# A change to a kernel

A Trainium2 kernel in Tile for eight cores. Each change is traced through the code before it is run; then its result is given, and at the end why.

## The inputs

From the reference program:

~~~python
kernel_name = 'mk_hybrid_d1_jaxref_r8_b0eea7'
~~~

The reference program's inputs, by name, type and shape, before any split over the cores:

~~~text
L0_attn_a_x: bfloat16 [4, 1024, 128]
L0_attn_a_Wv: bfloat16 [128, 256]
L0_attn_a_bv: bfloat16 [256]
L0_attn_a_Wg: bfloat16 [128, 256]
L0_attn_a_bg: bfloat16 [256]
L0_attn_a_Win: bfloat16 [128, 128]
L0_attn_a_bin_: bfloat16 [128]
L0_attn_a_Wout: bfloat16 [256, 128]
L0_attn_a_bout: bfloat16 [128]
L0_attn_a_g_qq: bfloat16 [128]
L0_attn_a_b_qq: bfloat16 [128]
L0_attn_a_g_qk: bfloat16 [128]
L0_attn_a_b_qk: bfloat16 [128]
L0_attn_a_g_lq: bfloat16 [128]
L0_attn_a_b_lq: bfloat16 [128]
L0_attn_a_g_lk: bfloat16 [128]
L0_attn_a_b_lk: bfloat16 [128]
L0_attn_b_q_w: bfloat16 [16, 64, 128]
L0_attn_b_q_b: bfloat16 [16, 1, 64]
L0_attn_b_k_w: bfloat16 [16, 64, 128]
L0_attn_b_k_b: bfloat16 [16, 1, 64]
L0_attn_b_v_w: bfloat16 [16, 64, 128]
L0_attn_b_v_b: bfloat16 [16, 1, 64]
L0_attn_b_l_w: bfloat16 [128, 1024]
L0_attn_b_l_b: bfloat16 [1, 128]
L0_ffn_Wr: bfloat16 [128, 8]
L0_ffn_W1: bfloat16 [8, 128, 512]
L0_ffn_b1: bfloat16 [8, 512]
L0_ffn_W2: bfloat16 [8, 512, 128]
L0_ffn_b2: bfloat16 [8, 128]
~~~

## The kernel

This version passes the check below. Lines that stand in the diff are not repeated here, as marked.

~~~python
import numpy as np
import ml_dtypes
from concourse import mybir
import concourse.bass as bass
from concourse.libnrt import (
    PhysicalAddress,
    get_dma_mask_from_physical,
    logical_to_physical_core_id,
)
AF = mybir.ActivationFunctionType
ALU = mybir.AluOpType
AX = mybir.AxisListType
BF = mybir.dt.bfloat16
F32 = mybir.dt.float32
U32 = mybir.dt.uint32
POOL = mybir.EngineType.Pool
GROUPS = [list(range(8))]
C_ID, C_US, C_MD, C_ML, C_ONE, C_I8 = 0, 128, 256, 384, 512, 640
C_W = 648
CAP = 160.0
def input_shard_spec():
    return {
        "L0_attn_a_x": (("core_a", "core_b"), "hbm", None),
        "L0_attn_b_q_w": ("hbm", None, None),
        "L0_attn_b_q_b": ("hbm", None, None),
        "L0_attn_b_k_w": ("hbm", None, None),
        "L0_attn_b_k_b": ("hbm", None, None),
        "L0_attn_b_v_w": ("hbm", None, None),
        "L0_attn_b_v_b": ("hbm", None, None),
        "L0_attn_b_l_w": (None, "hbm"),
    }
def _const_table():
    t = np.zeros((128, C_W), np.float32)
    k = np.arange(128)[:, None]
# ... lines 35 to 42 stand in the diff
def _first_engines(mask, n):
    out = 0
    for b in range(16):
        if mask >> b & 1 and n > 0:
            out |= 1 << b
            n -= 1
    assert n == 0
    return out
def _send_pair(tc, cc, sem, moves, n_eng=16):
    for arm in tc.SwitchCoreId([POOL], n=128):
        src = arm.pa.phys
        dst = src ^ 1
        pa = PhysicalAddress.from_phys(dst)
        mask = _first_engines(get_dma_mask_from_physical(src, dst), n_eng)
        o, i = moves(src & 1)
        cc.remote_dma(o, i, remote_sem=sem, pid=pa.pnc, routing_id=arm.pa.rid, dma_engine_mask=mask)
def kernel(tc, ins, outs):
    nc = tc.nc
    I = {k.replace("L0_", ""): v for k, v in ins.items()}
    out = outs[0]
    with (
        tc.sbuf_pool(name="const", bufs=1) as cp,
# ... lines 65 to 282 stand in the diff
        for s in range(4):
            nc.vector.max(t8[:, s, :], lg3[:, s, :])
        for s in range(4):
            nc.vector.max_index(ix[:, s, :], t8[:, s, :], lg3[:, s, :])
# ... lines 287 to 293 stand in the diff
        o1 = T([128, 4, 8], BF, "o1" + nm)
        M = T([128, 4, 8], BF, "M" + nm)
        nc.vector.tensor_tensor(o1[:], i8, ixf[:, :, 0:1].to_broadcast([128, 4, 8]), op=ALU.is_equal)
        nc.vector.tensor_tensor(M[:], i8, ixf[:, :, 1:2].to_broadcast([128, 4, 8]), op=ALU.is_equal)
        nc.vector.tensor_tensor(M[:], M[:], o1[:], op=ALU.add)
# ... lines 299 to 371 stand in the diff
    nc.vector.tensor_copy(xown[:], tr3[:])
    _send_pair(tc, cc, cc.sems[2], lambda odd: (xoth[:], xown[:]))
    cc.wait_inc(cc.sems[2], 16, acquire=[xoth[:]])
    x2b = T([128, 4, 128], F32, "x2b")
    nc.gpsimd.tensor_tensor(x2b[:], x2[:], lbb[:].unsqueeze(1).to_broadcast([128, 4, 128]), op=ALU.add)
    pp_cm.__exit__(None, None, None)
# ... lines 378 to 471 stand in the diff
        r = arm.logical % 8
        if r == 0:
            cc.wait_inc(gs, 7 * 8, acquire=[gath[:]])
        else:
            src = arm.pa.phys
            dst = logical_to_physical_core_id(arm.logical - r, arm.node_id_4, trn_type="TRN2")
            pa = PhysicalAddress.from_phys(dst)
            mask = _first_engines(get_dma_mask_from_physical(src, dst), 8)
            cc.remote_dma(gath[:, r, :], x4f, remote_sem=gs, pid=pa.pnc, routing_id=arm.pa.rid, dma_engine_mask=mask)
    of = out.rearrange("b (g p s) d -> p (b g) (s d)", p=128, s=4)
    nc.scalar.dma_start(out=of[:, 0, :], in_=x4f)
    nc.sync.dma_start(out=of[:, 1:8, :], in_=gath[:, 1:8, :])
~~~

## The check

Each version is built for the chip and then run in the instruction-level simulator with its race detector on. The run must end, and the outputs must be finite and agree with the reference within bounds. A version can fail by a data race, a semaphore race, a deadlock, NaN or inf, wrong values, a read of memory that it has not written, or a refusal by the build. The simulator fills memory that was never written with NaN and refuses most reads of bytes that still belong to an earlier tile. Tile gives a tile its slot at its first write; tiles of one tag take their slots in the order in which the code first writes them, while other ready work may be reordered; a deadlock over slots is found when the kernel is built.

## Change 1, to the kernel above

~~~diff
--- before.py
+++ after.py
@@ -35,8 +35,9 @@
     m = np.arange(128)[None, :]
     t[:, C_ID:C_ID + 128] = k == m
     t[:, C_US:C_US + 128] = k < m
-    t[:, C_MD:C_MD + 128] = ((k // 32 == m // 32) & (k <= m)) / 16.0
-    t[:, C_ML:C_ML + 128] = k // 32 < m // 32
+    kt, mt = 4 * (k % 32) + k // 32, 4 * (m % 32) + m // 32
+    t[:, C_MD:C_MD + 128] = ((kt // 32 == mt // 32) & (kt <= mt)) / 16.0
+    t[:, C_ML:C_ML + 128] = kt // 32 < mt // 32
     t[:, C_ONE:C_ONE + 128] = 1.0
     t[:, C_I8:C_I8 + 8] = np.arange(8)[None, :]
     return t.astype(ml_dtypes.bfloat16)
@@ -65,218 +66,270 @@
         tc.sbuf_pool(name="work", bufs=1) as wp,
     ):
         _body(tc, nc, I, out, cp, wp)
+PE, ACT, DVE, SP = (mybir.EngineType.PE, mybir.EngineType.Activation, mybir.EngineType.DVE, mybir.EngineType.SP)
 def _body(tc, nc, I, out, cp, wp):
-    def T(shape, dt, name):
-        return wp.tile(shape, dt, name=name)
-    x = cp.tile([128, 4, 128], BF, name="x")
-    nc.sync.dma_start(out=x[:], in_=I["attn_a_x"].rearrange("o (p s) d -> p (o s) d", s=4))
-    C = cp.tile([128, C_W], BF, name="C")
-    ctab = nc.inline_tensor(_const_table(), name="ctab")
-    nc.scalar.dma_start(out=C[:], in_=ctab[:, :])
-    rows = cp.tile([20, 128], BF, name="rows")
-    def row(ap2d, r, n=1):
-        nc.gpsimd.dma_start(out=rows[r:r + n, :], in_=ap2d)
-    win = cp.tile([128, 128], BF, name="win")
-    nc.scalar.dma_start(out=win[:], in_=I["attn_a_Win"][:, :])
-    wv = cp.tile([128, 256], BF, name="wv")
-    nc.sync.dma_start(out=wv[:], in_=I["attn_a_Wv"][:, :])
-    wg = cp.tile([128, 256], BF, name="wg")
-    nc.scalar.dma_start(out=wg[:], in_=I["attn_a_Wg"][:, :])
-    bvb = cp.tile([1, 256], BF, name="bvb")
-    nc.sync.dma_start(out=bvb[0:1, :], in_=I["attn_a_bv"].rearrange("(o c) -> o c", o=1))
-    row(I["attn_a_bin_"].rearrange("(o c) -> o c", o=1), 0)
-    row(I["attn_a_bg"].rearrange("(r c) -> r c", c=128), 1, 2)
-    for r, nm in enumerate(["g_qq", "b_qq", "g_qk", "b_qk", "g_lq", "b_lq", "g_lk", "b_lk"]):
-        row(I["attn_a_" + nm].rearrange("(o c) -> o c", o=1), 3 + r)
-    row(I["attn_b_q_b"].rearrange("(a h) o p -> a (o h p)", h=2), 11, 4)
-    row(I["attn_b_k_b"].rearrange("(a h) o p -> a (o h p)", h=2), 15, 4)
-    wout = cp.tile([128, 2, 128], BF, name="wout")
-    nc.sync.dma_start(out=wout[:], in_=I["attn_a_Wout"].rearrange("(c p) d -> p c d", p=128))
-    boutb = cp.tile([128, 128], BF, name="boutb")
-    nc.sync.dma_start(out=boutb[:], in_=I["attn_a_bout"].rearrange("(o c) -> o c", o=1).to_broadcast([128, 128]))
-    wr = cp.tile([128, 8], BF, name="wr")
-    nc.sync.dma_start(out=wr[:], in_=I["ffn_Wr"][:, :])
-    b1r = cp.tile([8, 512], BF, name="b1r")
-    nc.sync.dma_start(out=b1r[:], in_=I["ffn_b1"][:, :])
-    w1 = cp.tile([128, 8, 512], BF, name="w1")
-    w2 = cp.tile([128, 8, 4, 128], BF, name="w2")
-    for q in range(4):
-        nc.sync.dma_start(out=w1[:, 2 * q:2 * q + 2, :], in_=I["ffn_W1"][2 * q:2 * q + 2].rearrange("e c h -> c e h"))
-        nc.scalar.dma_start(out=w2[:, 2 * q:2 * q + 2], in_=I["ffn_W2"][2 * q:2 * q + 2].rearrange("e (p k) c -> p e k c", k=4))
-    b2blk = cp.tile([32, 4, 128], BF, name="b2blk")
-    nc.vector.memset(b2blk[:], 0.0)
-    for s in range(4):
-        nc.sync.dma_start(out=b2blk[8 * s:8 * s + 8, s, :], in_=I["ffn_b2"][:, :])
-    aw = {}
-    for nm in ("q", "k", "v"):
-        aw[nm] = cp.tile([128, 4, 128], BF, name=f"{nm}w")
-        nc.sync.dma_start(out=aw[nm][:], in_=I[f"attn_b_{nm}_w"].rearrange("(a h) p d -> (h p) a d", h=2))
-    lw = cp.tile([128, 4, 128], BF, name="lw")
-    nc.sync.dma_start(out=lw[:], in_=I["attn_b_l_w"].rearrange("c (a k) -> c a k", k=128))
-    vbb = cp.tile([128, 512], BF, name="vbb")
-    nc.sync.dma_start(out=vbb[:], in_=I["attn_b_v_b"].rearrange("h o p -> o (h p)").to_broadcast([128, 512]))
-    lbb = cp.tile([128, 128], BF, name="lbb")
-    nc.sync.dma_start(out=lbb[:], in_=I["attn_b_l_b"][:, :].to_broadcast([128, 128]))
+    def CT(shape, name, dt=BF):
+        return cp.tile(shape, dt, name=name)
+    W = {}
+    with tc.manual_schedule():
+        nc.scalar.preload_act_table_set("natural_log_exp_and_others")
+        x = CT([128, 4, 128], "x")
+        nc.sync.dma_start(out=x[:], in_=I["attn_a_x"].rearrange("o (p s) d -> p (o s) d", s=4))
+        C = CT([128, C_W], "C")
+        ctab = nc.inline_tensor(_const_table(), name="ctab")
+        nc.sync.dma_start(out=C[:], in_=ctab[:, :])
+        win = CT([128, 128], "win")
+        nc.sync.dma_start(out=win[:], in_=I["attn_a_Win"][:, :])
+        rowa = CT([3, 128], "rowa")
+        nc.sync.dma_start(out=rowa[0:1, :], in_=I["attn_a_bin_"].rearrange("(o c) -> o c", o=1))
+        wv = CT([128, 256], "wv")
+        nc.sync.dma_start(out=wv[:], in_=I["attn_a_Wv"][:, :])
+        wg = CT([128, 256], "wg")
+        nc.sync.dma_start(out=wg[:], in_=I["attn_a_Wg"][:, :])
+        bvb = CT([1, 256], "bvb")
+        nc.sync.dma_start(out=bvb[:], in_=I["attn_a_bv"].rearrange("(o c) -> o c", o=1))
+        nc.sync.dma_start(out=rowa[1:3, :], in_=I["attn_a_bg"].rearrange("(r c) -> r c", c=128))
+        rowb = CT([8, 128], "rowb")
+        for r, nm in enumerate(["g_lk", "b_lk", "g_qq", "b_qq", "g_qk", "b_qk", "g_lq", "b_lq"]):
+            nc.gpsimd.dma_start(out=rowb[r:r + 1, :], in_=I["attn_a_" + nm].rearrange("(o c) -> o c", o=1))
+        rowc = CT([8, 128], "rowc")
+        nc.gpsimd.dma_start(out=rowc[0:4, :], in_=I["attn_b_q_b"].rearrange("(a h) o p -> a (o h p)", h=2))
+        nc.gpsimd.dma_start(out=rowc[4:8, :], in_=I["attn_b_k_b"].rearrange("(a h) o p -> a (o h p)", h=2))
+        boutb = CT([128, 128], "boutb")
+        nc.sync.dma_start(out=boutb[:], in_=I["attn_a_bout"].rearrange("(o c) -> o c", o=1).to_broadcast([128, 128]))
+        wout = CT([128, 2, 128], "wout")
+        nc.sync.dma_start(out=wout[:], in_=I["attn_a_Wout"].rearrange("(c p) d -> p c d", p=128))
+        wr = CT([128, 8], "wr")
+        nc.sync.dma_start(out=wr[:], in_=I["ffn_Wr"][:, :])
+        b1r = CT([8, 512], "b1r")
+        nc.sync.dma_start(out=b1r[:], in_=I["ffn_b1"][:, :])
+        aw = {}
+        for nm in ("q", "k", "v"):
+            aw[nm] = CT([128, 4, 128], f"{nm}w")
+            nc.sync.dma_start(out=aw[nm][:], in_=I[f"attn_b_{nm}_w"].rearrange("(a h) p d -> (h p) a d", h=2))
+        lw = CT([128, 4, 128], "lw")
+        nc.sync.dma_start(out=lw[:], in_=I["attn_b_l_w"].rearrange("c (a k) -> c a k", k=128))
+        w1 = CT([128, 8, 512], "w1")
+        w2 = CT([128, 8, 4, 128], "w2")
+        for q in range(4):
+            nc.sync.dma_start(out=w1[:, 2 * q:2 * q + 2, :], in_=I["ffn_W1"][2 * q:2 * q + 2].rearrange("e c h -> c e h"))
+            nc.sync.dma_start(out=w2[:, 2 * q:2 * q + 2], in_=I["ffn_W2"][2 * q:2 * q + 2].rearrange("e (p k) c -> p e k c", k=4))
+        b2blk = CT([32, 4, 128], "b2blk")
+        nc.gpsimd.memset(b2blk[:], 0.0)
+        for s in range(4):
+            nc.sync.dma_start(out=b2blk[8 * s:8 * s + 8, s, :], in_=I["ffn_b2"][:, :])
+        vbb = CT([128, 512], "vbb")
+        nc.sync.dma_start(out=vbb[:], in_=I["attn_b_v_b"].rearrange("h o p -> o (h p)").to_broadcast([128, 512]))
+        lbb = CT([128, 128], "lbb")
+        nc.sync.dma_start(out=lbb[:], in_=I["attn_b_l_b"][:, :].to_broadcast([128, 128]))
+        kvrecv = CT([128, 256], "kvrecv")
+        kvdump = CT([128, 256], "kvdump")
+        cntr = [CT([128, 8], f"cntr{i}", F32) for i in range(2)]
+        cntd = [CT([128, 8], f"cntd{i}", F32) for i in range(2)]
+        xoth = CT([128, 512], "xoth")
+        proth = CT([128, 512], "proth")
+        gath = CT([128, 8, 512], "gath")
+        warm = CT([128, 512], "warm")
+        nc.vector.memset(warm[:], 0.0)
+        eps = CT([128, 1], "eps", F32)
+        nc.vector.memset(eps[:], 1e-5)
+        nc.gpsimd.memset(kvrecv[:], 0.0)
+        nc.gpsimd.memset(kvdump[:], 0.0)
+        for i in range(2):
+            nc.gpsimd.memset(cntr[i][:], 0.0)
+            nc.gpsimd.memset(cntd[i][:], 0.0)
+        nc.gpsimd.memset(gath[:, :, 0:1], 0)
+    shared = [kvrecv[:], kvdump[:], cntr[0][:], cntr[1][:], cntd[0][:], cntd[1][:], xoth[:], proth[:], gath[:]]
+    with tc.collective(replica_groups=GROUPS, shared_outs=shared, sems=6) as cc:
+        with tc.manual_schedule(engines={PE, ACT, DVE}):
+            _compute(tc, nc, out, cp, wp, cc, dict(locals()))
+def _compute(tc, nc, out, cp, wp, cc, L):
+    x, C, rowa, rowb, rowc, win, wv, wg, bvb, wout, boutb, wr, b1r, w1, w2, b2blk, aw, lw, vbb, lbb = (
+        L[k] for k in "x C rowa rowb rowc win wv wg bvb wout boutb wr b1r w1 w2 b2blk aw lw vbb lbb".split())
+    kvrecv, kvdump, cntr, cntd, xoth, proth, gath, warm, eps = (
+        L[k] for k in "kvrecv kvdump cntr cntd xoth proth gath warm eps".split())
     ident = C[:, C_ID:C_ID + 128]
     ustrict = C[:, C_US:C_US + 128]
     ones = C[:, C_ONE:C_ONE + 128]
-    kvrecv = cp.tile([128, 256], BF, name="kvrecv")
-    kvdump = cp.tile([128, 256], BF, name="kvdump")
-    cntr = [cp.tile([128, 8], F32, name=f"cntr{i}") for i in range(2)]
-    cntd = [cp.tile([128, 8], F32, name=f"cntd{i}") for i in range(2)]
-    xoth = cp.tile([128, 512], BF, name="xoth")
-    proth = cp.tile([128, 512], BF, name="proth")
-    gath = cp.tile([128, 8, 512], BF, name="gath")
-    nc.gpsimd.memset(kvrecv[:], 0.0)
-    nc.gpsimd.memset(kvdump[:], 0.0)
-    for i in range(2):
-        nc.gpsimd.memset(cntr[i][:], 0.0)
-        nc.gpsimd.memset(cntd[i][:], 0.0)
-    nc.gpsimd.memset(gath[:].bitcast(U32), 0)
-    shared = [kvrecv[:], kvdump[:], cntr[0][:], cntr[1][:], cntd[0][:], cntd[1][:], xoth[:], proth[:], gath[:]]
-    with tc.collective(replica_groups=GROUPS, shared_outs=shared, sems=6) as cc:
-        _compute(tc, nc, I, out, cp, wp, cc, dict(locals()))
-def _compute(tc, nc, I, out, cp, wp, cc, L):
-    x, C, rows, win, wv, wg, bvb, wout, boutb, wr, b1r, w1, w2, b2blk, aw, lw, vbb, lbb = (
-        L[k] for k in "x C rows win wv wg bvb wout boutb wr b1r w1 w2 b2blk aw lw vbb lbb".split())
-    ident, ustrict, ones = L["ident"], L["ustrict"], L["ones"]
-    kvrecv, kvdump, cntr, cntd, xoth, proth, gath = (
-        L[k] for k in "kvrecv kvdump cntr cntd xoth proth gath".split())
+    mm = nc.tensor.matmul
     def T(shape, dt, name):
         return wp.tile(shape, dt, name=name)
-    eps = cp.tile([128, 1], F32, name="eps")
-    nc.vector.memset(eps[:], 1e-5)
-    def layernorm(src, nm):
+    def flat(t):
+        return t[:].rearrange("p a b -> p (a b)")
+    def ln_stats(src, nm):
         st = T([128, 4, 6], F32, "st" + nm)
         mv = T([128, 4, 2], F32, "mv" + nm)
+        for s in range(4):
+            nc.vector.bn_stats(st[:, s, :], src[:, s, :])
+        for s in range(4):
+            nc.vector.bn_aggr(mv[:, s, :], st[:, s, :])
+        return mv
+    def ln_apply(src, mv, nm):
         rs = T([128, 4], F32, "rs" + nm)
         xn = T([128, 4, 128], BF, "xn" + nm)
-        for s in range(4):
-            nc.vector.bn_stats(st[:, s, :], src[:, s, :])
-        for s in range(4):
-            nc.vector.bn_aggr(mv[:, s, :], st[:, s, :])
         nc.scalar.activation(rs[:], mv[:, :, 1], AF.Ln, bias=eps[:])
         nc.scalar.activation(rs[:], rs[:], AF.Exp, scale=-0.5)
         for s in range(4):
-            nc.vector.tensor_scalar(xn[:, s, :], src[:, s, :], mv[:, s, 0:1], rs[:, s:s + 1],
-                                    op0=ALU.subtract, op1=ALU.mult)
+            eng = nc.gpsimd if s == 3 else nc.vector
+            eng.tensor_scalar(xn[:, s, :], src[:, s, :], mv[:, s, 0:1], rs[:, s:s + 1], op0=ALU.subtract, op1=ALU.mult)
         return xn
-    def transpose4(xn, ps, dst):
-        for s in range(4):
-            nc.tensor.transpose(ps[:, s * 128:(s + 1) * 128], xn[:, s, :], ident)
     pp_cm = tc.psum_pool(name="ps1", bufs=1)
     pp = pp_cm.__enter__()
-    def bank(dt=F32, n=512, tag="b", bufs=5):
+    def bank(dt=F32, n=512, tag="b", bufs=6):
         return pp.tile([128, n], dt, name=tag, tag=tag, bufs=bufs)
-    nc.scalar.preload_act_table_set("natural_log_exp_and_others")
-    cps = bank(BF, 128, "tr", 3)
-    nc.tensor.transpose(cps[:, 0:19], rows[0:19, :], C[0:19, C_ID:C_ID + 19])
-    cols = cp.tile([128, 19], F32, name="cols")
-    nc.vector.tensor_copy(cols[:], cps[:, 0:19])
-    b1ps = bank(BF, 128, "tr", 3)
-    for k in range(4):
-        nc.tensor.transpose(b1ps[:, 8 * k:8 * k + 8], b1r[:, k::4], C[0:8, C_ID:C_ID + 8])
-    b1c = cp.tile([128, 4, 8], F32, name="b1c")
-    nc.vector.tensor_copy(b1c[:].rearrange("p a b -> p (a b)"), b1ps[:, 0:32])
-    xpb = T([128, 4, 128], F32, "xpb")
-    nc.gpsimd.tensor_tensor(xpb[:], x[:], boutb[:].unsqueeze(1).to_broadcast([128, 4, 128]), op=ALU.add)
-    xn1 = layernorm(x, "1")
+    def small(dt=F32, n=512):
+        return bank(dt, n, "tr", 2)
+    wps = small()
+    for i in range(9):
+        mm(wps[:], warm[:, 0:128], warm[:], start=True, stop=True)
+    mv1 = ln_stats(x, "1")
+    xn1 = ln_apply(x, mv1, "1")
     nc.scalar.preload_act_table_set("silu_and_others")
-    trp = bank(BF, 512, "tr", 3)
+    cps = small(BF, 64)
+    nc.tensor.transpose(cps[:, 0:3], rowa[:], C[0:3, C_ID:C_ID + 3])
+    trp = small(BF)
     for s in range(4):
         nc.tensor.transpose(trp[:, s * 128:(s + 1) * 128], xn1[:, s, :], ident)
+    cola = cp.tile([128, 3], F32, name="cola")
     xT = T([128, 512], BF, "xT1")
-    nc.vector.tensor_copy(xT[:].rearrange("d (p s) -> d s p", s=4), trp[:].rearrange("d (s p) -> d s p", s=4))
+    def tok(ap, t, n=1):
+        return ap[:, 128 * t:128 * (t + n)]
+    def by_tile(ap):
+        return ap.rearrange("c (s t q) -> c t s q", s=4, t=4)
+    def by_row(ap):
+        return ap.rearrange("c (t s q) -> c t s q", s=4, t=4)
+    nc.vector.tensor_copy(by_row(xT[:]), by_tile(trp[:]))
+    nc.vector.tensor_copy(cola[:], cps[:, 0:3])
     xsp = bank()
-    nc.tensor.matmul(xsp[:], win[:], xT[:], start=True, stop=True)
+    mm(xsp[:], win[:], xT[:], start=True, stop=True)
     xs = T([128, 512], BF, "xs")
-    nc.scalar.activation(xs[:], xsp[:], AF.Silu, bias=cols[:, 0:1])
+    nc.scalar.activation(xs[:], xsp[:], AF.Silu, bias=cola[:, 0:1])
     v = T([128, 4, 256], BF, "v")
     for h in range(2):
         vp = bank()
         for i in range(2):
             t = 2 * h + i
-            nc.tensor.matmul(vp[:, i * 256:(i + 1) * 256], ones[0:1, :], bvb[0:1, :], start=True, stop=False)
-            nc.tensor.matmul(vp[:, i * 256:(i + 1) * 256], xT[:, t * 128:(t + 1) * 128], wv[:], start=False, stop=True)
+            mm(vp[:, i * 256:(i + 1) * 256], tok(xT[:], t), wv[:], start=True, stop=False)
+            mm(vp[:, i * 256:(i + 1) * 256], ones[0:1, :], bvb[0:1, :], start=False, stop=True)
         nc.scalar.activation(v[:, 2 * h:2 * h + 2, :].rearrange("p a b -> p (a b)"), vp[:], AF.Silu)
+    cpb = small(BF, 64)
+    nc.tensor.transpose(cpb[:, 0:8], rowb[:], C[0:8, C_ID:C_ID + 8])
+    colb = cp.tile([128, 8], F32, name="colb")
+    nc.vector.tensor_copy(colb[:], cpb[:, 0:8])
+    qk = {}
+    for j, nm in enumerate(("lk", "qq", "qk", "lq")):
+        qk[nm] = T([128, 512], BF, nm)
+        nc.vector.tensor_scalar(qk[nm][:], xs[:], colb[:, 2 * j:2 * j + 1], colb[:, 2 * j + 1:2 * j + 2],
+                                op0=ALU.mult, op1=ALU.add)
+        if nm == "lk":
+            lkp = small(BF)
+            for t in range(4):
+                nc.tensor.transpose(lkp[:, t * 128:(t + 1) * 128], tok(qk["lk"][:], t), ident)
+            lkt = T([128, 512], BF, "lkt")
+        if nm == "qq":
+            nc.vector.tensor_copy(lkt[:], lkp[:])
     gT = T([128, 2, 512], BF, "gT")
     for e in range(2):
         gp = bank()
-        nc.tensor.matmul(gp[:], wg[:, e * 128:(e + 1) * 128], xT[:], start=True, stop=True)
-        nc.scalar.activation(gT[:, e, :], gp[:], AF.Silu, bias=cols[:, 1 + e:2 + e])
-    qk = {}
-    for j, nm in ((3, "lk"), (0, "qq"), (1, "qk"), (2, "lq")):
-        qk[nm] = T([128, 512], BF, nm)
-        nc.vector.tensor_scalar(qk[nm][:], xs[:], cols[:, 3 + 2 * j:4 + 2 * j], cols[:, 4 + 2 * j:5 + 2 * j],
-                                op0=ALU.mult, op1=ALU.add)
-    lkp = bank(BF, 512, "tr", 3)
-    for t in range(4):
-        nc.tensor.transpose(lkp[:, t * 128:(t + 1) * 128], qk["lk"][:, t * 128:(t + 1) * 128], ident)
-    lkt = T([128, 512], BF, "lkt")
-    nc.vector.tensor_copy(lkt[:], lkp[:])
+        mm(gp[:], wg[:, e * 128:(e + 1) * 128], xT[:], start=True, stop=True)
+        nc.scalar.activation(gT[:, e, :], gp[:], AF.Silu, bias=cola[:, 1 + e:2 + e])
+    nc.scalar.preload_act_table_set("natural_log_exp_and_others")
     kvp = bank()
     for t in range(4):
-        nc.tensor.matmul(kvp[:, 0:256], lkt[:, t * 128:(t + 1) * 128], v[:, t, :], start=t == 0, stop=t == 3)
+        mm(kvp[:, 0:256], lkt[:, t * 128:(t + 1) * 128], v[:, t, :], start=t == 0, stop=t == 3)
     kvs = T([128, 256], BF, "kvs")
     nc.vector.tensor_copy(kvs[:], kvp[:, 0:256])
     _send_pair(tc, cc, cc.sems[0], lambda odd: ((kvdump if odd else kvrecv)[:], kvs[:]))
     cc.wait_inc(cc.sems[0], 16, acquire=[kvrecv[:], kvdump[:]])
-    kvt = T([128, 3, 256], BF, "kvt")
-    kva = bank()
-    for t in range(2):
-        nc.tensor.matmul(kva[:, t * 256:(t + 1) * 256], lkt[:, t * 128:(t + 1) * 128], v[:, t, :], start=True, stop=True)
-    nc.vector.tensor_copy(kvt[:, 0:2, :].rearrange("p a b -> p (a b)"), kva[:])
-    kvb = bank()
-    nc.tensor.matmul(kvb[:, 0:256], lkt[:, 256:384], v[:, 2, :], start=True, stop=True)
-    nc.vector.tensor_copy(kvt[:, 2, :], kvb[:, 0:256])
     qp = bank()
     lp = bank()
     for t in range(4):
         sl = slice(t * 128, (t + 1) * 128)
-        nc.tensor.matmul(qp[:, sl], qk["qk"][:, sl], qk["qq"][:, sl], start=True, stop=True)
+        mm(qp[:, sl], tok(qk["qk"][:], t), tok(qk["qq"][:], t), start=True, stop=True)
     for t in range(4):
         sl = slice(t * 128, (t + 1) * 128)
-        nc.tensor.matmul(lp[:, sl], qk["lk"][:, sl], qk["lq"][:, sl], start=True, stop=True)
+        mm(lp[:, sl], tok(qk["lk"][:], t), tok(qk["lq"][:], t), start=True, stop=True)
+    kvt = T([128, 3, 256], BF, "kvt")
+    kva = bank()
+    for t in range(2):
+        mm(kva[:, t * 256:(t + 1) * 256], lkt[:, t * 128:(t + 1) * 128], v[:, t, :], start=True, stop=True)
+    kvb = bank()
+    mm(kvb[:, 0:256], lkt[:, 256:384], v[:, 2, :], start=True, stop=True)
     md = C[:, C_MD:C_MD + 128].unsqueeze(1).to_broadcast([128, 4, 128])
     ml = C[:, C_ML:C_ML + 128].unsqueeze(1).to_broadcast([128, 4, 128])
     rm = T([128, 4, 128], BF, "rm")
     nc.vector.scalar_tensor_tensor(rm[:], qp[:].rearrange("p (a b) -> p a b", a=4), 0.0, md, op0=ALU.max, op1=ALU.mult)
     lm = T([128, 4, 128], BF, "lm")
     nc.vector.tensor_tensor(lm[:], lp[:].rearrange("p (a b) -> p a b", a=4), ml, op=ALU.mult)
-    r2 = T([128, 4, 128], BF, "r2")
-    nc.vector.tensor_tensor(r2[:], rm[:], rm[:], op=ALU.mult)
+    nc.scalar.activation(kvt[:, 0:2, :].rearrange("p a b -> p (a b)"), kva[:], AF.Copy)
+    nc.scalar.activation(kvt[:, 2, :], kvb[:, 0:256], AF.Copy)
+    nc.vector.tensor_tensor(rm[:], rm[:], rm[:], op=ALU.mult)
+    nc.vector.tensor_tensor(lm[:], rm[:], lm[:], op=ALU.add)
     og = T([128, 2, 512], BF, "og")
+    ops = [bank(), bank()]
     for e in range(2):
-        op = bank()
         es = slice(e * 128, (e + 1) * 128)
         for t in range(4):
-            sl = slice(t * 128, (t + 1) * 128)
-            nc.tensor.matmul(op[:, sl], v[:, t, es], lm[:, t, :], start=t == 0, stop=False, skip_group_check=True)
-        for t in range(4):
-            sl = slice(t * 128, (t + 1) * 128)
-            nc.tensor.matmul(op[:, sl], v[:, t, es], r2[:, t, :], start=False, stop=False, skip_group_check=True)
+            mm(tok(ops[e][:], t), v[:, t, es], lm[:, t, :], start=t == 0, stop=False, skip_group_check=True)
+    for e in range(2):
+        es = slice(e * 128, (e + 1) * 128)
         for t in range(3):
-            nc.tensor.matmul(op[:, (t + 1) * 128:512], kvt[:, t, es], qk["lq"][:, (t + 1) * 128:512],
-                             start=False, stop=False, skip_group_check=True)
-        nc.tensor.matmul(op[:], kvrecv[:, es], qk["lq"][:], start=False, stop=True, skip_group_check=True)
-        nc.vector.tensor_tensor(og[:, e, :], op[:], gT[:, e, :], op=ALU.mult)
-    yp = bank()
+            mm(tok(ops[e][:], t + 1, 3 - t), kvt[:, t, es], tok(qk["lq"][:], t + 1, 3 - t),
+               start=False, stop=False, skip_group_check=True)
+        mm(ops[e][:], kvrecv[:, es], qk["lq"][:], start=False, stop=True, skip_group_check=True)
+        nc.vector.tensor_tensor(by_tile(og[:, e, :]), by_row(ops[e][:]), by_row(gT[:, e, :]), op=ALU.mult)
+    xpb = T([128, 4, 128], F32, "xpb")
+    nc.gpsimd.tensor_tensor(xpb[:], x[:], boutb[:].unsqueeze(1).to_broadcast([128, 4, 128]), op=ALU.add)
+    x1 = T([128, 4, 128], F32, "x1")
+    yps = [bank(), bank()]
     for s in range(4):
+        yp = yps[s // 2]
         for e in range(2):
-            nc.tensor.matmul(yp[:, s * 128:(s + 1) * 128], og[:, e, s::4], wout[:, e, :], start=e == 0, stop=e == 1)
-    x1 = T([128, 4, 128], F32, "x1")
-    nc.vector.tensor_tensor(x1[:].rearrange("p a b -> p (a b)"), yp[:], xpb[:].rearrange("p a b -> p (a b)"), op=ALU.add)
-    nc.scalar.preload_act_table_set("natural_log_exp_and_others")
-    def ffn(xr, nm, sem, cr, cd, outdt, bank):
-        xn = layernorm(xr, "f" + nm)
-        trp = bank(BF, 512, "tr", 3)
+            mm(yp[:, (s % 2) * 128:(s % 2 + 1) * 128], og[:, e, s * 128:(s + 1) * 128], wout[:, e, :], start=e == 0, stop=e == 1)
+    for h in range(2):
+        nc.vector.tensor_tensor(x1[:, 2 * h:2 * h + 2, :], yps[h][:, 0:256].rearrange("p (a b) -> p a b", a=2),
+                                xpb[:, 2 * h:2 * h + 2, :], op=ALU.add)
+    wT = {}
+    b1c = cp.tile([128, 4, 8], F32, name="b1c")
+    colc = cp.tile([128, 8], F32, name="colc")
+    def prep_weights():
+        cpc = small(BF, 64)
+        nc.tensor.transpose(cpc[:, 0:8], rowc[:], C[0:8, C_ID:C_ID + 8])
+        for k in range(4):
+            nc.tensor.transpose(cpc[:, 8 + 8 * k:16 + 8 * k], b1r[:, k::4], C[0:8, C_ID:C_ID + 8])
+        nc.scalar.activation(colc[:], cpc[:, 0:8], AF.Copy)
+        nc.scalar.activation(b1c[:].rearrange("p a b -> p (a b)"), cpc[:, 8:40], AF.Copy)
+        for nm in ("q", "k", "v", "l"):
+            src = lw if nm == "l" else aw[nm]
+            tp = bank(BF)
+            for a in range(4):
+                nc.tensor.transpose(tp[:, a * 128:(a + 1) * 128], src[:, a, :], ident)
+            wT[nm] = T([128, 512], BF, "wT" + nm)
+            nc.scalar.activation(wT[nm][:], tp[:], AF.Copy)
+    def ffn(xr, nm, sem, cr, cd, outdt, bank, small, prep=None):
+        mv = ln_stats(xr, "f" + nm)
+        xn = ln_apply(xr, mv, "f" + nm)
+        if prep:
+            prep()
+        trp = small(BF)
         for s in range(4):
             nc.tensor.transpose(trp[:, s * 128:(s + 1) * 128], xn[:, s, :], ident)
         xT = T([128, 512], BF, "xTf" + nm)
         nc.vector.tensor_copy(xT[:], trp[:])
-        lg = bank(F32, 32, "tr", 3)
-        for s in range(4):
-            nc.tensor.matmul(lg[:, s * 8:(s + 1) * 8], xT[:, s * 128:(s + 1) * 128], wr[:], start=True, stop=True)
+        lg = small(F32, 32)
+        for s in range(4):
+            mm(lg[:, s * 8:(s + 1) * 8], xT[:, s * 128:(s + 1) * 128], wr[:], start=True, stop=True)
+        hTs = {}
+        def l1(e, dve=(3,)):
+            hT = wp.tile([128, 4, 512], BF, name="hT", tag="hT", bufs=3)
+            hTs[e] = hT
+            for k in range(4):
+                hp = bank()
+                mm(hp[:], w1[:, e, k::4], xT[:], start=True, stop=True)
+                if k in dve:
+                    nc.vector.tensor_scalar(hT[:, k, :], hp[:], b1c[:, k, e:e + 1], 0.0, op0=ALU.add, op1=ALU.max)
+                else:
+                    nc.scalar.activation(hT[:, k, :], hp[:], AF.Relu, bias=b1c[:, k, e:e + 1])
         lg3 = lg[:].rearrange("p (s e) -> p s e", s=4)
         t8 = T([128, 4, 8], F32, "t8" + nm)
         ix = T([128, 4, 8], U32, "ix" + nm)
@@ -287,7 +340,6 @@
         dd = T([128, 4, 8], F32, "dd" + nm)
         nc.vector.tensor_tensor(dd[:], lg3, t8[:, :, 0:1].to_broadcast([128, 4, 8]), op=ALU.subtract)
         ex = T([128, 4, 8], F32, "ex" + nm)
-        nc.scalar.activation(ex[:], dd[:], AF.Exp)
         ixf = T([128, 4, 2], F32, "ixf" + nm)
         nc.vector.tensor_copy(ixf[:], ix[:, :, 0:2])
         i8 = C[:, C_I8:C_I8 + 8].unsqueeze(1).to_broadcast([128, 4, 8])
@@ -299,73 +351,68 @@
         ms = T([128, 8], BF, "ms" + nm)
         with nc.allow_low_precision(reason="small integers, exact in bf16"):
             nc.vector.tensor_reduce(ms[:], M[:].rearrange("p s e -> p e s"), op=ALU.add, axis=AX.X)
-        cp_ = bank(F32, 64, "tr", 3)
-        nc.tensor.matmul(cp_[:, 0:8], ones, ms[:], start=True, stop=True)
+        l1(0, ())
+        nc.scalar.activation(ex[:], dd[:], AF.Exp)
+        cnt = small(F32, 64)
+        mm(cnt[:, 0:8], ones, ms[:], start=True, stop=True)
         cs = T([128, 8], F32, "cs" + nm)
-        nc.vector.tensor_copy(cs[:], cp_[:, 0:8])
+        nc.vector.tensor_copy(cs[:], cnt[:, 0:8])
         _send_pair(tc, cc, sem, lambda odd: ((cd if odd else cr)[:], cs[:]))
         cc.wait_inc(sem, 16, acquire=[cr[:], cd[:]])
-        ps_ = bank(F32, 64, "tr", 3)
-        for s in range(4):
-            nc.tensor.matmul(ps_[:, 8 * s:8 * s + 8], ustrict, ms[:], start=True, stop=s == 0)
+        pos = small(F32, 64)
+        for s in range(4):
+            mm(pos[:, 8 * s:8 * s + 8], ustrict, ms[:], start=True, stop=s == 0)
             for k in range(s):
-                nc.tensor.matmul(ps_[:, 8 * s:8 * s + 8], ident, M[:, k, :], start=False, stop=k == s - 1)
+                mm(pos[:, 8 * s:8 * s + 8], ident, M[:, k, :], start=False, stop=k == s - 1)
         sm = T([128, 4], F32, "sm" + nm)
         nc.vector.tensor_reduce(sm[:], ex[:], op=ALU.add, axis=AX.X)
         rc = T([128, 4], F32, "rc" + nm)
         nc.vector.reciprocal(rc[:], sm[:])
-        W = T([128, 4, 8], F32, "W" + nm)
-        nc.vector.tensor_tensor(W[:], ex[:], M[:], op=ALU.mult)
-        nc.vector.tensor_tensor(W[:], W[:], rc[:].unsqueeze(2).to_broadcast([128, 4, 8]), op=ALU.mult)
+        Wt = T([128, 4, 8], F32, "W" + nm)
+        nc.vector.tensor_tensor(Wt[:], ex[:], M[:], op=ALU.mult)
+        nc.vector.tensor_tensor(Wt[:], Wt[:], rc[:].unsqueeze(2).to_broadcast([128, 4, 8]), op=ALU.mult)
+        l1(1, (0,))
         pb = T([128, 4, 8], F32, "pb" + nm)
-        nc.vector.tensor_tensor(pb[:], ps_[:, 0:32].rearrange("p (s e) -> p s e", s=4),
+        nc.vector.tensor_tensor(pb[:], pos[:, 0:32].rearrange("p (s e) -> p s e", s=4),
                                 cr[:].unsqueeze(1).to_broadcast([128, 4, 8]), op=ALU.add)
         Wk = T([128, 4, 8], F32, "Wk" + nm)
-        nc.vector.scalar_tensor_tensor(Wk[:], pb[:], CAP, W[:], op0=ALU.is_lt, op1=ALU.mult)
+        nc.vector.scalar_tensor_tensor(Wk[:], pb[:], CAP, Wt[:], op0=ALU.is_lt, op1=ALU.mult)
         Wb = T([128, 4, 8], BF, "Wb" + nm)
         nc.vector.tensor_copy(Wb[:], Wk[:])
-        wtp = bank(BF, 128, "tr", 3)
+        acc = T([128, 4, 128], F32, "acc" + nm)
+        res = T([128, 4, 128], outdt, "res" + nm)
+        def l2(e):
+            y = bank()
+            hT = hTs.pop(e)
+            for s in range(4):
+                for k in range(4):
+                    mm(y[:, s * 128:(s + 1) * 128], hT[:, k, s * 128:(s + 1) * 128], w2[:, e, k, :],
+                       start=k == 0, stop=k == 3)
+            y3 = y[:].rearrange("p (s c) -> p s c", s=4)
+            if e < 7:
+                z = wp.tile([128, 4, 128], F32, name="z", tag="z", bufs=3)
+                nc.vector.tensor_tensor(z[:], y3, Wk[:, :, e:e + 1].to_broadcast([128, 4, 128]), op=ALU.mult)
+                nc.gpsimd.tensor_tensor(acc[:], acc[:], z[:], op=ALU.add)
+            else:
+                for s in range(4):
+                    nc.vector.scalar_tensor_tensor(res[:, s, :], y3[:, s, :], Wk[:, s, e:e + 1], acc[:, s, :],
+                                                   op0=ALU.mult, op1=ALU.add)
+        wtp = small(BF, 128)
         nc.tensor.transpose(wtp[0:32, :], Wb[:].rearrange("p s e -> p (s e)"), ident)
         wt = T([32, 128], BF, "wt" + nm)
         nc.vector.tensor_copy(wt[:], wtp[0:32, :])
-        bp = bank()
-        nc.tensor.matmul(bp[:], wt[:], b2blk[:].rearrange("p s c -> p (s c)"), start=True, stop=True)
-        acc = T([128, 4, 128], F32, "acc" + nm)
-        nc.vector.tensor_tensor(acc[:].rearrange("p s c -> p (s c)"), bp[:], xr[:].rearrange("p s c -> p (s c)"), op=ALU.add)
-        res = T([128, 4, 128], outdt, "res" + nm)
+        bp = small()
+        mm(bp[:], wt[:], b2blk[:].rearrange("p s c -> p (s c)"), start=True, stop=True)
+        nc.vector.tensor_tensor(flat(acc), bp[:], flat(xr), op=ALU.add)
         for e in range(8):
-            hT = wp.tile([128, 4, 512], BF, name="hT", tag="hT", bufs=3)
-            for k in range(4):
-                hp = bank()
-                nc.tensor.matmul(hp[:], w1[:, e, k::4], xT[:], start=True, stop=True)
-                if k < 3:
-                    nc.scalar.activation(hT[:, k, :], hp[:], AF.Relu, bias=b1c[:, k, e:e + 1])
-                else:
-                    nc.vector.tensor_scalar(hT[:, k, :], hp[:], b1c[:, k, e:e + 1], 0.0, op0=ALU.add, op1=ALU.max)
-            y = bank()
-            for s in range(4):
-                for k in range(4):
-                    nc.tensor.matmul(y[:, s * 128:(s + 1) * 128], hT[:, k, s * 128:(s + 1) * 128], w2[:, e, k, :],
-                                     start=k == 0, stop=k == 3)
-            z = wp.tile([128, 4, 128], F32, name="z", tag="z", bufs=3)
-            nc.vector.tensor_tensor(z[:], y[:].rearrange("p (s c) -> p s c", s=4),
-                                    Wk[:, :, e:e + 1].to_broadcast([128, 4, 128]), op=ALU.mult)
-            if e < 7:
-                nc.gpsimd.tensor_tensor(acc[:], acc[:], z[:], op=ALU.add)
-            else:
-                nc.vector.tensor_tensor(res[:], acc[:], z[:], op=ALU.add)
+            l2(e)
+            if e < 6:
+                l1(e + 2)
         return res
-    x2 = ffn(x1, "1", cc.sems[1], cntr[0], cntd[0], F32, bank)
-    wT = {}
-    for nm in ("q", "k", "v", "l"):
-        src = lw if nm == "l" else aw[nm]
-        tp = bank(BF, 512, "tr", 3)
-        for a in range(4):
-            nc.tensor.transpose(tp[:, a * 128:(a + 1) * 128], src[:, a, :], ident)
-        wT[nm] = T([128, 512], BF, "wT" + nm)
-        nc.vector.tensor_copy(wT[nm][:], tp[:])
-    xn3 = layernorm(x2, "3")
-    tr3 = bank(BF, 512, "tr", 3)
+    x2 = ffn(x1, "1", cc.sems[1], cntr[0], cntd[0], F32, bank, small, prep_weights)
+    mv3 = ln_stats(x2, "3")
+    xn3 = ln_apply(x2, mv3, "3")
+    tr3 = small(BF)
     for s in range(4):
         nc.tensor.transpose(tr3[:, s * 128:(s + 1) * 128], xn3[:, s, :], ident)
     xown = T([128, 512], BF, "xown")
@@ -378,94 +425,117 @@
     halves = (xown, xoth)
     x3 = T([128, 4, 128], F32, "x3")
     with tc.psum_pool(name="ps2", bufs=1) as p2:
-        def sc():
-            return p2.tile([128, 1024], F32, name="sc", tag="sc", bufs=3)
-        qT, kT = {}, {}
-        def proj(nm, a, dst, col):
-            ps = sc()
-            for h in range(2):
-                nc.tensor.matmul(ps[:, h * 512:(h + 1) * 512], wT[nm][:, a * 128:(a + 1) * 128], halves[h][:],
-                                 start=True, stop=True)
-            t = wp.tile([128, 1024], BF, name=f"{nm}T", tag=f"{nm}T", bufs=2)
-            nc.vector.tensor_scalar(t[:], ps[:], L_cols[:, col + a:col + a + 1], None, op0=ALU.add)
-            dst[a] = t
-        L_cols = cols
+        def misc(n=512):
+            return p2.tile([128, n], F32, name="misc", tag="misc", bufs=2)
+        P = {"q": {}, "k": {}}
+        def proj(nm, a, h, eng="dve"):
+            ps = misc()
+            mm(ps[:], wT[nm][:, a * 128:(a + 1) * 128], halves[h][:], start=True, stop=True)
+            if h == 0:
+                P[nm][a] = wp.tile([128, 1024], BF, name=f"{nm}T", tag=f"{nm}T", bufs=2)
+            dst = P[nm][a][:, h * 512:(h + 1) * 512]
+            c = a if nm == "q" else 4 + a
+            if eng == "dve":
+                nc.vector.tensor_scalar(dst, ps[:], colc[:, c:c + 1], None, op0=ALU.add)
+            else:
+                nc.scalar.activation(dst, ps[:], AF.Identity, bias=colc[:, c:c + 1])
         vt = T([128, 8, 512], BF, "vt")
-        def vproj(i):
-            ps = sc()
-            for j in range(2):
-                t = 2 * i + j
-                nc.tensor.matmul(ps[:, j * 512:(j + 1) * 512], halves[t // 4][:, (t % 4) * 128:(t % 4 + 1) * 128],
-                                 wT["v"][:], start=True, stop=True)
-            nc.vector.tensor_tensor(vt[:, 2 * i:2 * i + 2, :], ps[:].rearrange("p (a b) -> p a b", a=2),
-                                    vbb[:].unsqueeze(1).to_broadcast([128, 2, 512]), op=ALU.add)
+        def vproj(t):
+            ps = misc()
+            mm(ps[:], halves[t // 4][:, (t % 4) * 128:(t % 4 + 1) * 128], wT["v"][:], start=True, stop=True)
+            nc.vector.tensor_tensor(vt[:, t, :], ps[:], vbb[:], op=ALU.add)
         ctxT = T([128, 4, 1024], BF, "ctxT")
-        pend = []
-        cur = {}
-        def flush_one():
-            a, kt, es, vp = pend.pop(0)
+        S, E, Z, V, X = {}, {}, {}, {}, {}
+        def scores(a, kt, h):
+            s = p2.tile([128, 1024], F32, name="sc", tag="sc", bufs=2)
+            hs = slice(64 * h, 64 * h + 64)
+            for c in range(2):
+                mm(s[:, c * 512:(c + 1) * 512], P["k"][a][hs, kt * 128:(kt + 1) * 128],
+                   P["q"][a][hs, c * 512:(c + 1) * 512], start=True, stop=True)
+            if h == 0:
+                Z[a, kt] = wp.tile([128, 2], F32, name="zz", tag="zz", bufs=4)
+            e_ = wp.tile([128, 1024], BF, name="E", tag="E", bufs=8)
+            nc.scalar.activation(e_[:], s[:], AF.Exp, scale=0.125, accum_out=Z[a, kt][:, h:h + 1])
+            E[a, kt, h] = e_
+        def vscale(a, kt):
+            rz = wp.tile([128, 2], F32, name="rz", tag="rz", bufs=4)
+            nc.vector.reciprocal(rz[:], Z[a, kt][:])
+            vp = wp.tile([128, 2, 64], BF, name="vp", tag="vp", bufs=4)
+            nc.vector.tensor_tensor(vp[:], vt[:, kt, a * 128:(a + 1) * 128].rearrange("p (h d) -> p h d", h=2),
+                                    rz[:].unsqueeze(2).to_broadcast([128, 2, 64]), op=ALU.mult)
+            V[a, kt] = vp
+        def ctx(a, kt):
             if kt == 0:
-                cur["ctx"] = p2.tile([128, 1024], F32, name="ctx", tag="ctx", bufs=1)
-            ctx = cur["ctx"]
-            for c in range(2):
+                X[a] = [p2.tile([128, 512], F32, name=f"ctx{c}", tag=f"ctx{c}", bufs=1) for c in range(2)]
+            for c in (1, 0):
                 for h in range(2):
-                    nc.tensor.matmul(ctx[64 * h:64 * h + 64, c * 512:(c + 1) * 512], vp[:, h, :],
-                                     es[h][:, c * 512:(c + 1) * 512], start=kt == 0, stop=kt == 7)
-            if kt == 7:
-                nc.vector.tensor_copy(ctxT[:, a, :], ctx[:])
-        proj("q", 0, qT, 11)
-        proj("k", 0, kT, 15)
-        for a in range(4):
-            for kt in range(8):
-                s2 = [sc(), sc()]
-                for c in range(2):
-                    for h in range(2):
-                        hs = slice(64 * h, 64 * h + 64)
-                        nc.tensor.matmul(s2[h][:, c * 512:(c + 1) * 512], kT[a][hs, kt * 128:(kt + 1) * 128],
-                                         qT[a][hs, c * 512:(c + 1) * 512], start=True, stop=True)
-                z = wp.tile([128, 2], F32, name="zz", tag="zz", bufs=4)
-                es = []
-                for h in range(2):
-                    e_ = wp.tile([128, 1024], BF, name="E", tag="E", bufs=8)
-                    nc.scalar.activation(e_[:], s2[h][:], AF.Exp, scale=0.125, accum_out=z[:, h:h + 1])
-                    es.append(e_)
-                if a == 0 and kt % 2 == 0:
-                    vproj(kt // 2)
-                rz = wp.tile([128, 2], F32, name="rz", tag="rz", bufs=4)
-                nc.vector.reciprocal(rz[:], z[:])
-                vp = wp.tile([128, 2, 64], BF, name="vp", tag="vp", bufs=4)
-                nc.vector.tensor_tensor(vp[:], vt[:, kt, a * 128:(a + 1) * 128].rearrange("p (h d) -> p h d", h=2),
-                                        rz[:].unsqueeze(2).to_broadcast([128, 2, 64]), op=ALU.mult)
-                pend.append((a, kt, es, vp))
-                if len(pend) > 2:
-                    flush_one()
-                if a < 3 and kt == 3:
-                    proj("q", a + 1, qT, 11)
-                if a < 3 and kt == 5:
-                    proj("k", a + 1, kT, 15)
-        while pend:
-            flush_one()
-        prt = sc()
-        for s in range(4):
-            for a in range(4):
-                nc.tensor.matmul(prt[:, s * 128:(s + 1) * 128], ctxT[:, a, 512 + s * 128:512 + (s + 1) * 128],
-                                 wT["l"][:, a * 128:(a + 1) * 128], start=a == 0, stop=a == 3)
+                    mm(X[a][c][64 * h:64 * h + 64, :], V[a, kt][:, h, :], E[a, kt, h][:, c * 512:(c + 1) * 512],
+                       start=kt == 0, stop=kt == 7)
+        def ctx_out(a):
+            for c in (1, 0):
+                if a == 3:
+                    nc.scalar.activation(ctxT[:, a, c * 512:c * 512 + 256], X[a][c][:, 0:256], AF.Copy)
+                    nc.vector.tensor_copy(ctxT[:, a, c * 512 + 256:c * 512 + 512], X[a][c][:, 256:512])
+                else:
+                    nc.vector.tensor_copy(ctxT[:, a, c * 512:(c + 1) * 512], X[a][c][:])
+        LIN = {}
+        def lin(a, c):
+            if a == 0:
+                LIN[c] = misc()
+            for s in range(4):
+                mm(LIN[c][:, s * 128:(s + 1) * 128], ctxT[:, a, c * 512 + s * 128:c * 512 + (s + 1) * 128],
+                   wT["l"][:, a * 128:(a + 1) * 128], start=a == 0 and s == 0, stop=a == 3, skip_group_check=True)
+        seq = [(a, kt) for a in range(4) for kt in range(8)]
+        LAG = 2
+        extra = {}
+        def at(a, kt, f):
+            extra.setdefault((a, kt), []).append(f)
+        for t in range(8):
+            at(0, max(t - 1, 0), lambda t=t: vproj(t))
+        for a in range(3):
+            at(a, 3, lambda a=a: proj("q", a + 1, 0))
+            at(a, 4, lambda a=a: proj("q", a + 1, 1))
+            at(a, 5, lambda a=a: proj("k", a + 1, 0))
+            at(a, 6, lambda a=a: proj("k", a + 1, 1))
+        for i, (a, c) in enumerate([(a, c) for a in range(3) for c in range(2)]):
+            at(3, 2 + i if i < 6 else 7, lambda a=a, c=c: lin(a, c))
+        proj("q", 0, 0, "act")
+        proj("k", 0, 0)
+        proj("q", 0, 1, "act")
+        proj("k", 0, 1)
+        for i, (a, kt) in enumerate(seq):
+            scores(a, kt, 0)
+            if i >= LAG:
+                ctx(*seq[i - LAG])
+                if seq[i - LAG][1] == 7:
+                    ctx_out(seq[i - LAG][0])
+            scores(a, kt, 1)
+            if i >= 1:
+                vscale(*seq[i - 1])
+            for f in extra.get((a, kt), ()):
+                f()
+        vscale(*seq[-1])
+        ctx(*seq[-2])
+        ctx(*seq[-1])
+        ctx_out(3)
+        lin(3, 1)
         prs = T([128, 512], BF, "prs")
-        nc.vector.tensor_copy(prs[:], prt[:, 0:512])
+        nc.scalar.activation(prs[:, 0:256], LIN[1][:, 0:256], AF.Copy)
+        nc.vector.tensor_copy(prs[:, 256:512], LIN[1][:, 256:512])
         _send_pair(tc, cc, cc.sems[3], lambda odd: (proth[:], prs[:]))
         cc.wait_inc(cc.sems[3], 16, acquire=[proth[:]])
-        pro = sc()
-        for s in range(4):
-            for a in range(4):
-                nc.tensor.matmul(pro[:, s * 128:(s + 1) * 128], ctxT[:, a, s * 128:(s + 1) * 128],
-                                 wT["l"][:, a * 128:(a + 1) * 128], start=a == 0, stop=a == 3)
+        lin(3, 0)
         x3a = T([128, 512], F32, "x3a")
-        nc.vector.tensor_tensor(x3a[:], pro[:, 0:512], x2b[:].rearrange("p s c -> p (s c)"), op=ALU.add)
-        nc.vector.tensor_tensor(x3[:].rearrange("p s c -> p (s c)"), x3a[:], proth[:], op=ALU.add)
+        nc.vector.tensor_tensor(x3a[:], LIN[0][:], flat(x2b), op=ALU.add)
+        for h in range(2):
+            hs = slice(h * 256, h * 256 + 256)
+            nc.vector.tensor_tensor(flat(x3)[:, hs], x3a[:, hs], proth[:, hs], op=ALU.add)
     with tc.psum_pool(name="ps3", bufs=1) as p3:
-        def bank3(dt=F32, n=512, tag="b", bufs=5):
+        def bank3(dt=F32, n=512, tag="b", bufs=6):
             return p3.tile([128, n], dt, name=tag + "3", tag=tag, bufs=bufs)
-        x4 = ffn(x3, "2", cc.sems[4], cntr[1], cntd[1], BF, bank3)
+        def small3(dt=F32, n=512):
+            return bank3(dt, n, "tr", 2)
+        x4 = ffn(x3, "2", cc.sems[4], cntr[1], cntd[1], BF, bank3, small3)
     x4f = x4[:].rearrange("p s c -> p (s c)")
     gs = cc.sems[5]
     for arm in tc.SwitchCoreId([POOL], n=512):
~~~

### Trace

1. Hunks in order.
 - `_const_table`: `C_MD` and `C_ML` are built from permuted indices `kt`, `mt`.
 - `_body`: loads move into `tc.manual_schedule()`. `rows` splits into `rowa`, `rowb`, `rowc`. `warm` is new, and the `gath` memset shrinks to `gath[:, :, 0:1]`.
 - Attention a: PSUM tags become "b" 6 and "tr" 2. Token order changes through `by_tile`/`by_row`. `rm` and `lm` are updated in place, and `ops` and `yps` are pairs.
 - `prep_weights`, `ffn`: `l1`/`l2` split, `hT` 3 slots, and the last expert is fused into `res`.
 - Attention b: tags `misc` 2, `sc` 2, `ctx0`/`ctx1` 1. Scores, context and output projection are software pipelined.
 - `ps3`: tags 6 and 2.

2. Token order. `x` holds token 4p+s at [p, s]. `trp` column is s*128+p with p=32t+q. The copy `by_row(xT[:])` from `by_tile(trp[:])` puts that token at column 128t+32s+q. Within tile t, k=32s+q is token 128t+4q+s, and `kt = 4*(k%32)+k//32` gives 4q+s. For k=33: s=1, q=1, kt=5, which is right. The masks therefore compare true positions, and `v`, `lkt`, `gT` and `qk` all use this order.

3. Return to rows. `by_tile(og[:, e, :])` is written from `by_row(ops[e][:])`, so og column is s*128+p. `og[:, e, s*128:(s+1)*128]` then feeds x1[:, s, :], agreeing with `xpb`. The patterns have three free dims, and only one input is PSUM, as the Trainium skill's PSUM page requires of VectorE.

4. Column constants. `rowb` order is lk, qq, qk, lq, each g then b. The loop reads colb 2j and 2j+1 in the same order. `rowc` 0:4 is q and 4:8 is k, and `proj` uses `c = a if nm == "q" else 4 + a`. `rowa` transposes to an odd 3 columns. The PSUM page says an odd count of 2-byte elements zeroes the next half-word. That is column 3 of `cps`, which nobody reads.

5. Accumulation in `ops`. `start=t == 0` clears the bank's bits, t=0 overwrites 0:128, and t=1..3 find clear bits and overwrite. The kvt matmuls add to 128:512, 256:512 and 384:512, then `kvrecv` adds over the whole bank. `lm` now holds r²+lm before one matmul: the same sum with one more bf16 rounding. In `yps`, each s finishes e=0,1 before the next start, so cleared bits lose no data.

6. PSUM slots, ps1: 6+2 = 8 banks. Does a fixed engine order wait on a slot whose reader comes later?
 - "tr": wps, cps, trp, cpb, lkp, cpc, trp, lg, cnt, pos, wtp, bp, tr3. trp takes wps, which has no reader. cpb takes trp after the xT copy, and lkp takes cps after the `cola` copy. lg takes cpc after both ACT copies, pos takes lg after `dd`, and bp takes pos after `pb`. Each closes in code order.
 - "b": xsp, vp, vp, gp, gp, kvp, then qp, lp, kva, kvb, ops0, ops1, yps0, yps1. ops1 takes kvp, read by `kvs`; yps0 takes qp, read by `rm`. The four tp tiles take kva, kvb, ops0 and ops1, all read earlier.

7. `ffn` pipeline. l1(0) and l1(1) precede l2(0). At e=0: l2(0), l1(2). At e=1: l2(1), l1(3), which takes hT0's slot after l2(0) read it. At e=5 comes l1(7); e=6,7 only l2. `z` serves e=0..6. At e=7 `res` is y*Wk+acc, with acc ordered behind GpSimd's adds by data dependence. `Relu`, `Copy` and `Identity` are filler functions of every set by the ScalarE page, and `Exp`/`Ln` run after the second `natural_log_exp_and_others` preload.

8. Attention b: misc 2 + sc 2×2 + ctx 2 = 8 banks. Trip i=0: scores, then vproj(0) and vproj(1). i=1: vscale(0,0) reads vt[0], written one trip before. i=2: ctx(0,0) uses V from trip 1. Middle, (1,3): q2 takes q0's slot, last read at (0,7). i=9 runs ctx(0,7) and `ctx_out(0)`; i=10 starts X[1] in the freed bank. E holds at most six of 8.
 Last: trip 31 does ctx of seq[29] and vscale of seq[30]. The tail does vscale of seq[31], then ctx of both.

9. `lin`. LIN[0] starts at (3,2) and LIN[1] at (3,3). No later misc tile exists, since vproj ends at (0,6) and proj at (2,6). a=2 is lin'd at (3,6) and (3,7), and `ctx_out(2)` runs at (3,1). Only the first s at a=0 has `start`; the others overwrite clear bits and later a add. This closes.
 Row tiles: h=0 and h=1 scores go to different `sc` tiles, so the PSUM page's ban on different row tiles in one bank at once is not met. `ctx` writes 64h partitions, different quadrants.

10. Semaphores. Each of the six still has one send and one wait, 16 apiece and 7*8 on the last, and `_send_pair` is untouched. Each send's data comes from trace-earlier work.

11. GpSimd additions. `eng.tensor_scalar` for s=3 reads `src`, `mv` and `rs` in SBUF and writes `xn` in SBUF, so no PSUM operand arises. `b2blk` memset precedes its four DMA writes on the same tile.

12. `gath`. Does anyone read bytes that the smaller memset leaves out? `nc.gpsimd.memset(gath[:, :, 0:1], 0)` writes 2 bytes of each 1024-byte row block. On r==0 the seven peers fill `gath[:, r, :]` whole, and `wait_inc(gs, 7 * 8, acquire=[gath[:]])` precedes the read of 1:8. Block 0 is not read. On r≠0 no peer writes, yet `nc.sync.dma_start(out=of[:, 1:8, :], in_=gath[:, 1:8, :])` runs there too. Columns 1..511 are never written there and carry the NaN fill to that core's `out`.

13. Does step 12 count? In the passing kernel those cores wrote zeros for groups 1..7, which cannot agree with the reference, so the compared output must be core 0's, the only one holding all groups. Core 0 is fully written. No arithmetic reads the stray bytes; only a DMA copy does. The tile has a write before its read. What remains is whether the simulator objects to a plain copy of the fill on the other cores; the printed lines do not settle that.

14. Weighing. Masks, slots, accumulation flags, pipeline lags and semaphores close. The one open place is the unfilled part of `gath` on seven cores, which would show as NaN or an unwritten read. Riskiest new access: the final `gath[:, 1:8, :]` read. On the compared core it is closed by `wait_inc(gs, 7 * 8, acquire=[gath[:]])`. The forecast is a pass, with real doubt kept for the other cores.

Verdict before the run: it passes the check (chance of passing: 62 in 100).

### Result

The version read memory that it had not written, or went out of bounds.

~~~text
concourse.bass_interp.WorkerFailure: Worker process crashed during simulation: 3 (exit code 1), 4 (exit code 1), 5 (exit code 1), 6 (exit code 1)
Worker 3 raised RuntimeError: Attempt to read data for sbuf tensor gath_174 (id: 36) accessed memory that's partially uninitialized
(The other workers' errors are in this exception's `raised`, and on stderr.)
~~~

## Trying a fix

Step 12 found it. Workers 3 to 6 report `gath_174` (id: 36) partially uninitialized: no peer writes there, yet the last `nc.sync.dma_start` reads `gath[:, 1:8, :]`, which the shrunken memset leaves mostly unwritten. The simulator checks a DMA's reads too, so the whole tile needs a fill.

~~~diff
--- before.py
+++ after.py
@@ -139,5 +139,5 @@
             nc.gpsimd.memset(cntr[i][:], 0.0)
             nc.gpsimd.memset(cntd[i][:], 0.0)
-        nc.gpsimd.memset(gath[:, :, 0:1], 0)
+        nc.gpsimd.memset(gath[:].bitcast(U32), 0)
     shared = [kvrecv[:], kvdump[:], cntr[0][:], cntr[1][:], cntd[0][:], cntd[1][:], xoth[:], proth[:], gath[:]]
     with tc.collective(replica_groups=GROUPS, shared_outs=shared, sems=6) as cc:
~~~

The restored U32 fill, used by the passing kernel, writes every byte of `gath` on all cores before the collective, so the final DMA reads zeros or peers' rows. It adds no tile, semaphore or slot, and runs after the other memsets in the fixed order. The message named a late read, so the schedule was built and workers 3 to 6 got through most of the kernel. A race or wrong value elsewhere could still be hidden, but the trace's slots, masks and flags hold on recounting. Chance of passing: 88 in 100.

The patched version passed the check.

The run confirms that the full fill of `gath` ends the unwritten read, and no second fault showed; the patched version was not run on a chip. It cures the fault and gives up only the narrowed memset. Block 0, which nobody reads, need not be filled. The forecast's "The message named a late read" holds only through the kernel: the message names a tensor and no instruction, but only the last `nc.sync.dma_start` reads `gath`, so worker 3 had got that far; how far workers 4 to 6 had got is not shown. Its "Workers 3 to 6 report `gath_174`" says more than is printed: the error naming `gath_174` is worker 3's, and of workers 4 to 6 only the exit codes are shown.

## Why change 1 failed

The deciding rule is the check's own, here for a plain DMA out of SBUF: no read of memory that the version has not written. It holds for each core and each byte, so a DMA out of `gath[:, 1:8, :]` needs all seven blocks written on that core. Before the change, `nc.gpsimd.memset(gath[:].bitcast(U32), 0)` over the whole tile protected the cores to which no peer sends.

On a chip (not run) the DMA would copy stale bytes where the passing versions put zeros, into groups no reference comparison can be using. Only the checker objects.

The trace in hindsight. Step 12 reached the fault: "Columns 1..511 are never written there". Step 13 then argued it away. "The tile has a write before its read" treats one written element per row block as covering the block, though the check speaks of memory, and step 12 had itself counted 2 bytes per 1024-byte block.

Step 13 also said that "the printed lines do not settle" whether a plain copy of the fill is refused. The check settles it: a plain DMA's read of SBUF not written fails, with no exception for bytes nobody compares. Reasoning from which core's output is compared answers whether values would be wrong, not whether the read is allowed. Step 12's "carry the NaN fill" was off too: the read itself was refused.

Step 8's "at most six of 8" `E` tiles is true but loose. `ctx` runs between the two `scores` calls, so in code order the peak is five. The conclusion holds, and the patched version passed with these lines unchanged.

To carry over. When a memset of a receive buffer is narrowed, list for every core, not only the collecting one, which bytes each later read covers and who wrote them. In this check a plain DMA of unwritten SBUF fails even if nobody uses the copy.
